# A change to a kernel

A Trainium2 kernel in raw Bass. Each change is traced through the code before it is run; then its result is given, and at the end why.

## The inputs

From the reference program:

~~~python
kernel_name = 'mk_adaln_d1_jaxref_r8_da27e5'
~~~

The reference program's inputs, by name, type and shape:

~~~text
L0_attn_x: float32 [32, 256, 128]
L0_attn_in_proj_w: float32 [256, 128]
L0_attn_in_proj_b: float32 [256]
L0_attn_conv_w: float32 [128, 1, 4]
L0_attn_conv_b: float32 [128]
L0_attn_A_log: float32 [128, 32]
L0_attn_B_w: float32 [32, 128]
L0_attn_B_b: float32 [32]
L0_attn_C_w: float32 [32, 128]
L0_attn_C_b: float32 [32]
L0_attn_dt_w: float32 [128, 128]
L0_attn_dt_b: float32 [128]
L0_attn_out_w: float32 [128, 128]
L0_attn_out_b: float32 [128]
L0_attn_ln_g: float32 [128]
L0_attn_ln_beta: float32 [128]
L0_ffn_Wg: float32 [128, 8]
L0_ffn_Wu: float32 [8, 128, 256]
L0_ffn_Wd: float32 [8, 256, 128]
L0_ffn_W1: float32 [128, 256]
L0_ffn_W2: float32 [256, 128]
L0_c: float32 [32, 128]
L0_wmod: float32 [128, 768]
~~~

## The kernel

This version passes the check below. Parts that the changes do not touch are left out, as marked.

~~~python
from contextlib import ExitStack
import numpy as np
import concourse.bass as bass
from concourse import mybir
F32 = mybir.dt.float32
BF16 = mybir.dt.bfloat16
U32 = mybir.dt.uint32
ALU = mybir.AluOpType
ACT = mybir.ActivationFunctionType
NB, L, D, N, K = 32, 256, 128, 32, 4
F, E, MOD = 256, 8, 6
P = 128
T = 16
TOK = T * NB
NT = TOK // P
SPT = P // NB
CH = L // T
BQ = P // N
BG = NB // BQ
HT = T // 2
COLS = P // NB
FT = F // P
EX = E + 1
ROWS = 32
HALVES = 2
HG = BG // HALVES
HBUF = 2
BATCHES, PER = 4, 4
TILES = (2 * TOK - E) // P + E
SIZES = [min(PER, TILES - m * PER) for m in range(BATCHES)]
SLOTS = TILES * P
SHARED = BATCHES
TAKES = 2
FAR = 1.0e9
CLIP, EPS = 10.0, 1e-5
DT_MIN, DT_MAX, DT_IN_MAX = 0.001, 0.2, 20.0
GATE_MIN = 0.25
UPS = [(2, SHARED), (8, 0), (9, 1), (12, 2), (13, 3)]
DECAYS_AT = [(0, 1, 0, 0, 4), (1, 1, 0, 4, 12), (2, 1, 0, 12, 14), (4, 1, 0, 14, 19), (5, 1, 0, 19, 23), (6, 1, 0, 23, N),
             (7, 0, 1, 0, 6), (8, 0, 1, 6, 10), (10, 0, 1, 10, 15), (11, 0, 1, 15, 22), (12, 0, 1, 22, 26), (14, 0, 1, 26, N)]
EXP_TABLE_AT = (4, 10, 14)
WORK = [
    (0, "a", "prep", "turn_next"), (0, "b", "prep", "xc"),
    (1, "a", "prep", "xc_next"), (1, "b", "moe", "down3"),
    (2, "a", "post", "turn_y"),
    (3, "a", "scan", "c1"), (3, "b", "prep", "z"),
# ... lines 47 to 59 left out
STAGES = ("norm", "prep", "scan", "post", "ffn", "moe")
LAG = {"norm": -2, "prep": -1, "scan": 0, "post": 1, "ffn": 2, "moe": 3}
USES = {s: sum(u[2] == s for u in WORK) for s in STAGES}
ROUNDS = range(-2, CH)
TAIL = ("down3", "turn_y", "proj", "turn2", "logits")
DENSE = (CH - 2, CH - 1)
ORDER = [(q, e) for q in DENSE for e in range(EX)]
def active(stage, c):
    return 0 <= c - LAG[stage] < CH
def work_before(c):
    return sum(USES[s] * min(max(c - LAG[s], 0), CH) for s in STAGES)
def work_count(name, c):
    if c == CH:
        return work_before(CH) + 1 + TAIL.index(name)
    n = 0
    for _, _, stage, use in WORK:
        n += active(stage, c)
        if use == name:
            return work_before(c) + n
    raise KeyError(name)
def up_place(m, c):
    return len(UPS) * (c - LAG["ffn"]) + [batch for _, batch in UPS].index(m)
def up_of(n):
    return UPS[n % len(UPS)][1], n // len(UPS) + LAG["ffn"]
def down_round(m, c):
    return c + (m == 3)
def weights_loaded(m, q):
    return 16 * (sum(SIZES[m % 2::2]) * q + sum(SIZES[m % 2:m + 1:2]))
def macros(body):
    for c in ROUNDS:
        body(c)
def adaln_block(nc, x, in_w, in_b, conv_w, conv_b, a_log, b_w, b_b, c_w, c_b, dt_w, dt_b, out_w, out_b,
                ln_g, ln_beta, wg, w_ffn, c_t, wmod, out, slots_in, slots_out):
    ctx = ExitStack()
    with ctx:
        def sb(name, shape, dt=F32):
            return ctx.enter_context(nc.sbuf_tensor(name, shape, dt))
        def ps(name, shape):
            return ctx.enter_context(nc.psum_tensor(name, shape, F32))
        def sem(name):
            return ctx.enter_context(nc.semaphore(name))
# ... lines 101 to 109 left out
        in_b_sb = sb("in_b_sb", [P, 2])
        conv_w_sb = sb("conv_w_sb", [P, K])
        conv_b_sb = sb("conv_b_sb", [P, 1])
        neg_a = sb("neg_a", [P, N])
# ... lines 114 to 139 left out
        h = sb("h", [P, NT + 1, D])
        h_res = sb("h_res", [P, 2, TOK])
        h_t = sb("h_t", [P, TOK + NB])
        xc = sb("xc", [P, (T + K - 1) * NB])
        cv = sb("cv", [P, TOK])
        xs = sb("xs", [P, TOK])
        z_act = sb("z_act", [P, 2, TOK])
        dt = sb("dt", [P, 2, TOK])
        dtx = sb("dtx", [P, TOK])
        scratch = sb("scratch", [P, TOK])
        dt_raw = scratch
        dtx_tok = sb("dtx_tok", [P, NT, D])
        b_tok = sb("b_tok", [P, NT, N])
        b_rows = sb("b_rows", [P, NT, ROWS // BQ, N, BQ])
        c_diag = sb("c_diag", [P, T * BG, NB])
        decay = sb("decay", [P, TOK // BQ, N, BQ])
        state = sb("state", [P, 2, BG * D])
        y_tok = sb("y_tok", [P, NT, D])
        yz = sb("yz", [P, TOK])
        o = sb("o", [P, NT, D])
        bn2 = sb("bn2", [P, NT, 6])
# ... lines 161 to 169 left out
        h2 = sb("h2", [P, NT, D])
        h2_t = sb("h2_t", [P, TOK])
        lg = sb("lg", [P, NT, E])
        top_v = sb("top_v", [P, NT, 8])
# ... lines 174 to 195 left out
        base = sb("base", [P, 2, NT, D])
        hid = sb("hid", [P, HBUF, FT, TOK])
        w_dense = decay[:, 0:E * (F + FT * D) // (N * BQ), :, :].rearrange("p g n b -> p (g n b)")\
            .rearrange("p (e f) -> p e f", e=E)
# ... lines 200 to 204 left out
        y_ps = ps("y_ps", [P, NT, D])
        up_ps = [ps(f"up_ps{f}", [P, TOK]) for f in range(FT)]
        work = ps("work", [P, TOK])
        params_in = sem("params_in")
        ffn_in = sem("ffn_in")
# ... lines 210 to 216 left out
        set_up = sem("set_up")
# ... lines 218 to 221 left out
        work_read = sem("work_read")
# ... lines 223 to 227 left out
        h_scaled = sem("h_scaled")
        h_done = sem("h_done")
        h_res_done = sem("h_res_done")
        conv_step = sem("conv_step")
        xs_done = sem("xs_done")
        dt_exp_done = sem("dt_exp_done")
# ... lines 234 to 286 left out
        block = ctx.enter_context(nc.Block())
        params = [(in_w_sb[:, :], in_w), (in_b_sb[:, :], in_b), (conv_w_sb[:, :], conv_w), (conv_b_sb[:, :], conv_b),
                  (neg_a[:, :], a_log), (b_w_sb[:, :], b_w), (b_b_row[:, :], b_b), (c_w_sb[:, :], c_w),
                  (c_b_col[:, :], c_b), (dt_w_sb[:, :], dt_w), (dt_b_sb[:, :], dt_b), (out_w_sb[:, :], out_w),
# ... lines 291 to 294 left out
        LOADS = 16 * (SPT + 1)
        MOVES = 16 * SPT
        GATHERS = 16 * TAKES * NT
        def rows(t):
            return slice(t * NB, (t + 1) * NB)
        def dense_bank(n, f):
            return up_ps[f][:, :] if n % 2 == 0 else scan_ps[:, 2 + f, :]
        def at_step(k):
            return [u[1:] for u in WORK if u[0] == k]
        @block.sync
        def _(sp):
            def load_x(q):
                for t in range(SPT):
                    sp.dma_start(x_in[rows(t), 0:NT, :], x_steps[q, t]).then_inc(x_loaded, 16)
                ahead = min(q + 1, CH - 1) if isinstance(q, int) else q + 1
                sp.dma_start(x_in[rows(0), NT, :], x_steps[ahead, 0][:, 0, :]).then_inc(x_loaded, 16)
# ... lines 311 to 322 left out
            def find_experts(q, m):
                return [sp.value_load(expert[0:1, q % 2, s:s + 1], min_val=0, max_val=E - 1)
                        for s in range(m * PER, m * PER + SIZES[m])]
            def load_weights(m, q, experts):
                if m < 2 and q >= 1:
                    sp.wait_ge(work_full, work_count(f"down{m + 2}", q + 1 + m))
                if m >= 2:
                    sp.wait_ge(work_full, work_count(f"down{m - 2}", q + 2))
                for u in range(SIZES[m]):
                    sp.dma_start(w_batch[:, m % 2, u, :],
                                 w_ffn[bass.ds(experts[m * PER + u] + 1, 1)].rearrange("o p f -> (o p) f"))\
                      .then_inc(w_loaded[m % 2], 16)
            def load_slots(m, q):
                if m < 2 and q >= 1:
                    sp.wait_ge(work_full, work_count(f"turnx{m + 2}", q + 1))
                if m >= 2:
                    sp.wait_ge(work_full, work_count(f"turnx{m - 2}", q + 2))
                sp.dma_start(xg[:, m % 2, 0:SIZES[m], :],
                             slots_in[q % 2][m * PER * P:(m * PER + SIZES[m]) * P, :].rearrange("(u p) d -> p u d", p=P))\
                  .then_inc(xg_loaded[m % 2], 16)
            def store_slots(m, q):
                sp.wait_ge(work_read, work_count(f"down{m}", down_round(m, q + 2)))
                if m < 2 and q >= 2:
                    sp.wait_ge(gathered, GATHERS * (q - 1))
                sp.dma_start(slots_out[q % 2][m * PER * P:(m * PER + SIZES[m]) * P, :].rearrange("(u p) d -> p u d", p=P),
                             yo[:, m % 2, 0:SIZES[m], :]).then_inc(yo_stored[m % 2], 16)
            def store_out(q):
                for t in range(SPT):
                    sp.dma_start(out_steps[q, t], base[rows(t), q % 2, :, :]).then_inc(stored, 16)
# ... lines 352 to 355 left out
                    store_slots(3, c - 3)
                if ffn:
                    q = c - 2
                    sp.wait_ge(expert_done, q + 1)
                    experts = find_experts(q, 0)
                    load_weights(0, q, experts)
                    experts += find_experts(q, 1)
                    sp.wait_ge(scattered, GATHERS * (q + 1))
                    load_slots(0, q)
                    load_slots(1, q)
                    load_weights(1, q, experts)
                    experts += find_experts(q, 2) + find_experts(q, 3)
                    load_slots(2, q)
                    load_slots(3, q)
                    load_weights(2, q, experts)
                    load_weights(3, q, experts)
                if scan:
                    if c >= 1:
                        sp.wait_ge(x2_step, 3 * c)
                    for t in range(SPT):
                        sp.dma_start(x_res[rows(t), :, :], x_steps[c, t]).then_inc(x_res_loaded, 16)
                if ffn:
                    store_slots(0, c - 2)
                    store_slots(1, c - 2)
                if c == CH - 1:
                    sp.wait_ge(decay_turned, HALVES * (T * c + SPT))
                    for e in range(E):
                        sp.dma_start(w_dense[:, e, :], w_ffn[e + 1]).then_inc(dense_in, 16)
                if 0 < c + 3 < CH:
                    sp.wait_ge(xn_done, (NT + 1) * (c + 3))
                    load_x(c + 3)
                if moe:
                    q = c - 3
                    sp.wait_ge(final_step, 2 * (q + 1))
                    store_out(q)
            macros(body)
            q = CH - 3
            store_slots(2, q)
            store_slots(3, q)
            sp.wait_ge(final_step, 2 * (q + 1))
            store_out(q)
            sp.wait_ge(stored, MOVES * (q + 1))
            sp.wait_ge(final_step, 2 * (q + 2))
            store_out(q + 1)
            sp.wait_ge(last_step, 2)
            store_out(q + 2)
            sp.wait_ge(stored, MOVES * CH)
        CONSTS = 3 + 1 + 3
        CLIPPED = 3 + 1 + 5 + E + 2 + E * PER + TILES + 1
        @block.gpsimd
        def _(pool):
            nc.gpsimd.memset(ident[:, :], 0.0).then_inc(ident_set, 1)
            nc.gpsimd.memset(row_mask[:, :], 0.0).then_inc(ident_set, 1)
            pool.wait_ge(ident_set, 2)
            nc.gpsimd.affine_select(out=ident[:, :], in_=ident[:, :], compare_op=ALU.not_equal, fill=1.0, base=0,
                                    pattern=[[-1, P]], channel_multiplier=1).then_inc(diag_set, 1)
            for i in range(P // ROWS):
                pool.wait_ge(diag_set, i + 1)
                nc.gpsimd.affine_select(out=row_mask[:, :], in_=row_mask[:, :], compare_op=ALU.not_equal, fill=1.0,
                                        base=-i * ROWS, pattern=[[-1, ROWS]], channel_multiplier=1).then_inc(diag_set, 1)
            pool.wait_ge(diag_set, P // ROWS + 1)
            nc.gpsimd.memset(ones[:, :], 1.0).then_inc(ident_set, 1)
            pool.wait_ge(ident_set, 3)
            nc.gpsimd.affine_select(out=tri[:, :], in_=ones[:, :], compare_op=ALU.is_gt, fill=0.0, base=0,
                                    pattern=[[1, P]], channel_multiplier=-1).then_inc(diag_set, 1)
            pool.wait_ge(set_up, CONSTS)
            def settle():
                pool.wait_ge(started, 1)
            def inverse_root(var, ve, rstd, n, mv_done, ve_done, rstd_done, q, per):
                pool.wait_ge(mv_done, per * (q + 1))
                nc.gpsimd.tensor_tensor(ve[:, :], var, eps_t[:, 0:1].broadcast_to([P, n]), ALU.add).then_inc(ve_done, 1)
                pool.wait_ge(ve_done, q + 1)
                nc.gpsimd.tensor_tensor(rstd[:, :], ve[:, :], minus_half[:, 0:1].broadcast_to([P, n]),
                                        ALU.pow).then_inc(rstd_done, 1)
            def b_tile(half, i, q):
                if i == 0:
                    pool.wait_ge(b_kept, q + 1)
                    if q >= 1:
                        pool.wait_ge(added, HALVES * (T * (q - 1) + HT * (half + 1)))
                j = 2 * half + i
                last = nc.gpsimd.tensor_tensor(
                    b_rows[:, j, :, :, :],
                    b_tok[:, j, :].unsqueeze(1).unsqueeze(3).broadcast_to([P, ROWS // BQ, N, BQ]),
                    row_mask[:, :].rearrange("p (a b) -> p a b", b=BQ).unsqueeze(2).broadcast_to([P, ROWS // BQ, N, BQ]),
                    ALU.mult)
                if i == 1:
                    last.then_inc(rows_done[half], 1)
            def gather(q, i, tiles=range(NT)):
                for j in tiles:
                    nc.gpsimd.indirect_dma_start(
                        yg[:, i, j, :], None, slots_out[q % 2][:, :],
                        bass.IndirectOffsetOnAxis(ap=place[:, q % 2, i * NT + j:i * NT + j + 1], axis=0))\
                      .then_inc(gathered, 16)
            def body(c):
                norm, prep, scan, post, ffn, moe = (active(s, c) for s in STAGES)
                later = not isinstance(c, int)
                for k in range(T):
                    if k == 0 and scan:
                        b_tile(1, 0, c)
                        b_tile(1, 1, c)
                    if k == 1 and prep:
                        q = c + 1
                        pool.wait_ge(work_read, work_count("xc", c))
                        if later or q >= 1:
                            pool.wait_ge(xs_done, q)
                        n = (K + K) * q
                        for tap in range(K):
                            dst = cv if tap == 0 else scratch
                            if tap == 1 and q >= 1:
                                pool.wait_ge(dt_done, q)
                            if tap >= 2:
                                pool.wait_ge(conv_step, n + 2 * tap - 1)
                            if tap == K - 1:
                                pool.wait_ge(work_read, work_count("xc_next", c))
                            nc.gpsimd.tensor_tensor(dst[:, :], xc[:, tap * NB:tap * NB + TOK],
                                                    conv_w_sb[:, tap:tap + 1].broadcast_to([P, TOK]), ALU.mult)\
                              .then_inc(conv_step, 1)
                            if tap >= 1:
                                pool.wait_ge(conv_step, n + 2 * tap)
                                nc.gpsimd.tensor_tensor(cv[:, :], cv[:, :], scratch[:, :], ALU.add).then_inc(conv_step, 1)
                        pool.wait_ge(conv_step, n + 2 * K - 1)
                        nc.gpsimd.tensor_tensor(xc[:, 0:2 * NB], xc[:, TOK:TOK + 2 * NB],
                                                zero_t[:, 0:1].broadcast_to([P, 2 * NB]), ALU.add).then_inc(conv_step, 1)
                    if k == 3 and ffn:
                        q = c - 2
                        pool.wait_ge(h2_step, 2 * (q + 1))
                        pool.wait_ge(place_done, q + 1)
                        if q == 0:
                            pool.wait_ge(zeroed, 64)
                        if q >= 2:
                            pool.wait_ge(xg_loaded[0], 32 * (q - 1))
                            pool.wait_ge(xg_loaded[1], 32 * (q - 1))
                        for i in range(TAKES):
                            for j in range(NT):
                                nc.gpsimd.indirect_dma_start(
                                    slots_in[q % 2][:, :],
                                    bass.IndirectOffsetOnAxis(ap=place[:, q % 2, i * NT + j:i * NT + j + 1], axis=0),
                                    h2[:, j, :], None).then_inc(scattered, 16)
                    if k == 5 and prep:
                        q = c + 1
                        if later or q >= 2:
                            pool.wait_ge(work_read, work_count("proj", c))
                        settle()
                        nc.gpsimd.tensor_tensor(h_res[:, q % 2, :].rearrange("p (j d) -> p j d", j=NT), h[:, 0:NT, :],
                                                out_b_row[:, :, :].broadcast_to([P, NT, D]), ALU.add).then_inc(h_res_done, 1)
                    if k == 6 and moe:
                        q = c - 3
                        pool.wait_ge(yo_stored[0], 32 * (q + 1))
                        pool.wait_ge(yo_stored[1], 32 * (q + 1))
                        if q >= 1:
                            pool.wait_ge(final_step, 2 * q)
                        gather(q, 0)
                        gather(q, 1, range(0, NT // 2))
                    if k == 7 and post:
                        q = c - 1
                        inverse_root(mv2[:, :, 1], ve2, rstd2, NT, mv2_done, ve2_done, rstd2_done, q, NT)
                    if k == 8 and moe:
                        gather(c - 3, 1, range(NT // 2, NT))
                    if k == 9 and ffn:
                        q = c - 2
                        pool.wait_ge(x2_step, 3 * (q + 1))
                        pool.wait_ge(base_step, 2 * q + 1)
                        nc.gpsimd.tensor_tensor(base[:, q % 2, :, :], base[:, q % 2, :, :], x2[:, :, :],
                                                ALU.add).then_inc(base_step, 1)
                    if k == 10:
                        if post:
                            q = c - 1
                            pool.wait_ge(on_done, NT * (q + 1))
                            nc.gpsimd.tensor_tensor(o[:, :, :], o[:, :, :], gate_g[:, :, :].broadcast_to([P, NT, D]),
                                                    ALU.mult).then_inc(x2_step, 1)
                            pool.wait_ge(x2_step, 3 * q + 1)
                            nc.gpsimd.tensor_tensor(o[:, :, :], o[:, :, :], gate_beta[:, :, :].broadcast_to([P, NT, D]),
                                                    ALU.add).then_inc(x2_step, 1)
                            pool.wait_ge(x2_step, 3 * q + 2)
                            pool.wait_ge(x_res_loaded, MOVES * (q + 1))
                            if q >= 1:
                                pool.wait_ge(base_step, 2 * q)
                                pool.wait_ge(n2_done, NT * q)
                            nc.gpsimd.tensor_tensor(x2[:, :, :], o[:, :, :], x_res[:, :, :], ALU.add).then_inc(x2_step, 1)
                    if k == 10 and norm:
                        inverse_root(mv1[:, :, 1], ve1, rstd1, NT + 1, mv1_done, ve1_done, rstd1_done, c + 2, NT + 1)
                    if k == 10 and prep:
                        b_tile(0, 0, c + 1)
                    if k == 11 and norm:
                        q = c + 2
                        if c == -2:
                            settle()
                        pool.wait_ge(xn_done, (NT + 1) * (q + 1))
                        nc.gpsimd.tensor_tensor(h[:, :, :], h[:, :, :], scale_a[:, :, :].broadcast_to([P, NT + 1, D]),
                                                ALU.mult).then_inc(h_scaled, 1)
                        pool.wait_ge(h_scaled, q + 1)
                        nc.gpsimd.tensor_tensor(h[:, :, :], h[:, :, :], shift_a[:, :, :].broadcast_to([P, NT + 1, D]),
                                                ALU.add).then_inc(h_done, 1)
                    if k == 11 and prep:
                        q = c + 1
                        pool.wait_ge(dt_done, q + 1)
                        if later or q >= 1:
                            pool.wait_ge(work_full, work_count("dtx1", c))
                        nc.gpsimd.tensor_tensor(dtx[:, :], dt[:, q % 2, :], xs[:, :], ALU.mult).then_inc(dtx_done, 1)
                    if k == 12 and post:
                        q = c - 1
                        inverse_root(mv3[:, :, 1], ve3, rstd3, NT, mv3_done, ve3_done, rstd3_done, q, NT)
                    if k == 12 and prep:
                        b_tile(0, 1, c + 1)
                    if k == 13:
                        if post:
                            q = c - 1
                            pool.wait_ge(n2_done, NT * (q + 1))
                            nc.gpsimd.tensor_tensor(h2[:, :, :], h2[:, :, :], scale_b[:, :, :].broadcast_to([P, NT, D]),
                                                    ALU.mult).then_inc(h2_step, 1)
                            pool.wait_ge(h2_step, 2 * q + 1)
                            nc.gpsimd.tensor_tensor(h2[:, :, :], h2[:, :, :], shift_b[:, :, :].broadcast_to([P, NT, D]),
                                                    ALU.add).then_inc(h2_step, 1)
                    if k == 15 and moe:
                        q = c - 3
                        pool.wait_ge(weighed, q + 1)
                        pool.wait_ge(base_step, 2 * (q + 1))
                        nc.gpsimd.tensor_tensor(yg[:, 0, :, :], yg[:, 0, :, :], gate_b[:, :, :].broadcast_to([P, NT, D]),
                                                ALU.mult).then_inc(final_step, 1)
                        pool.wait_ge(final_step, 2 * q + 1)
                        nc.gpsimd.tensor_tensor(base[:, q % 2, :, :], base[:, q % 2, :, :], yg[:, 0, :, :],
                                                ALU.add).then_inc(final_step, 1)
            macros(body)
            q = CH - 1
            pool.wait_ge(yo_stored[0], 32 * (q - 1))
            pool.wait_ge(yo_stored[1], 32 * (q - 1))
            pool.wait_ge(final_step, 2 * (q - 2))
            gather(q - 2, 0)
            pool.wait_ge(x2_step, 3 * q)
            pool.wait_ge(base_step, 2 * (q - 1) + 1)
            nc.gpsimd.tensor_tensor(base[:, (q - 1) % 2, :, :], base[:, (q - 1) % 2, :, :], x2[:, :, :],
                                    ALU.add).then_inc(base_step, 1)
            inverse_root(mv2[:, :, 1], ve2, rstd2, NT, mv2_done, ve2_done, rstd2_done, q, NT)
            pool.wait_ge(on_done, NT * (q + 1))
            nc.gpsimd.tensor_tensor(o[:, :, :], o[:, :, :], gate_g[:, :, :].broadcast_to([P, NT, D]),
                                    ALU.mult).then_inc(x2_step, 1)
# ... lines 592 to 625 left out
        def _(act):
# ... lines 627 to 630 left out
            nc.scalar.activation(cond[:, :], cond[:, :], ACT.Silu).then_inc(cond_ready, 1)
            act.wait_ge(set_up, CLIPPED)
            nc.scalar.activation(neg_a[:, :], neg_a[:, :], ACT.Exp).then_inc(a_exp, 1)
            act.wait_ge(started, 1)
            def settle():
                act.wait_ge(started, 1)
            def exp_table():
                act.preload_act_table_set("natural_log_exp_and_others")
            def full(name, c):
                act.wait_ge(work_full, work_count(name, c))
            def decays(half, q, n0, n1):
                if n0 == 0:
                    act.wait_ge(dt_done, q + 1)
                    if not isinstance(q, int) or q >= 1:
                        act.wait_ge(decay_turned, HALVES * (T * (q - 1) + HT * (half + 1)))
                for n in range(n0, n1):
                    tokens = slice(half * HT * NB, (half + 1) * HT * NB)
                    groups = slice(half * HT * BG, (half + 1) * HT * BG)
                    nc.scalar.activation(decay[:, groups, n, :], dt[:, q % 2, tokens].rearrange("p (g b) -> p g b", b=BQ), ACT.Exp,
                                         scale=neg_a[:, n:n + 1]).then_inc(decay_made[half], 1)
            def gelu(m, c):
                n = up_place(m, c)
                width = TOK if m == SHARED else SIZES[m] * P
                for f in range(FT):
                    act.wait_ge(up_done[f], n + 1)
                    if f == 0 and n >= HBUF:
                        old, at = up_of(n - HBUF)
                        act.wait_ge(work_full, work_count(f"down{old}", down_round(old, at)))
                    nc.scalar.activation(hid[:, n % HBUF, f, 0:width], up_ps[f][:, 0:width], ACT.Gelu).then_inc(gelu_done[f], 1)
            def keep_slots(m, c):
                full(f"turnx{m}", c)
                n = up_place(m, c)
                if n >= 1:
                    act.wait_ge(up_done[FT - 1], n)
                nc.scalar.activation(xg_t[:, 0:SIZES[m] * P], work[:, 0:SIZES[m] * P], ACT.Copy).then_inc(work_read, 1)
            def keep_down(m, c):
                full(f"down{m}", c)
                n = 2 * (c - (3 if m == 3 else 2)) + m // 2
                if n >= 1:
                    act.wait_ge(yo_stored[m % 2], 16 * n)
                nc.scalar.activation(yo[:, m % 2, 0:SIZES[m], :].rearrange("p u d -> p (u d)"), work[:, 0:SIZES[m] * D],
                                     ACT.Copy).then_inc(work_read, 1)
            def dtx_half(half, q):
                if not isinstance(q, int) or q >= 1:
                    act.wait_ge(added, HALVES * (T * (q - 1) + HT * (half + 1)))
                nc.scalar.activation(dtx_tok[:, 2 * half:2 * half + 2, :],
                                     work[:, 0:2 * D].rearrange("p (j d) -> p j d", d=D), ACT.Copy).then_inc(work_read, 1)
            def body(c):
                norm, prep, scan, post, ffn, moe = (active(s, c) for s in STAGES)
                for k in range(T):
# ... lines 681 to 686 left out
                    if k == 0 and prep:
                        full("turn_next", c)
                        nc.scalar.activation(h_t[:, TOK:], work[:, 0:NB], ACT.Copy).then_inc(work_read, 1)
                    if k == 1 and prep:
                        full("xc", c)
                        if c >= 0:
                            act.wait_ge(conv_step, 2 * K * (c + 1))
                        nc.scalar.activation(xc[:, 2 * NB:2 * NB + TOK], work[:, :], ACT.Identity,
                                             bias=in_b_sb[:, 0:1]).then_inc(work_read, 1)
                    if k == 2 and moe:
# ... lines 697 to 699 left out
                    if k == 3 and prep:
                        q = c + 1
                        act.wait_ge(conv_step, 2 * K * q + 2 * K - 1)
                        if q >= 1:
                            act.wait_ge(work_full, work_count("c1", c))
                            act.wait_ge(dtx_done, q)
                        for i in range(P // ROWS):
                            last = nc.scalar.activation(
                                xs[:, :].rearrange("p (j i s b) -> p i j s b", j=NT, i=P // ROWS, s=SPT)[:, i],
                                cv[:, :].rearrange("p (j s i b) -> p i j s b", j=NT, i=P // ROWS, s=SPT)[:, i],
                                ACT.Silu, bias=conv_b_sb[:, 0:1])
                        last.then_inc(xs_done, 1)
                    if k == 4 and prep:
                        q = c + 1
                        full("z", c)
                        if q >= 2:
                            act.wait_ge(work_read, work_count("turn_y", c))
                        settle()
                        nc.scalar.activation(z_act[:, q % 2, :], work[:, :], ACT.Silu,
                                             bias=in_b_sb[:, 1:2]).then_inc(work_read, 1)
# ... lines 720 to 755 left out
                    if k == 15 and norm:
                        full("turn", c)
                        nc.scalar.activation(h_t[:, 0:TOK], work[:, :], ACT.Copy).then_inc(work_read, 1)
                    if k in EXP_TABLE_AT and (prep or post or ffn):
                        exp_table()
# ... lines 761 to 764 left out
            def dense_gelus(n):
                if n == 0:
                    act.wait_ge(work_full, work_count("down2", CH - 1))
                elif n == 1:
                    act.wait_ge(work_full, work_count("down3", CH))
                else:
                    act.wait_ge(dense_full, n - 1)
                for f in range(FT):
                    act.wait_ge(dense_up[f], n + 1)
                    nc.scalar.activation(hid[:, n % HBUF, f, :], dense_bank(n, f), ACT.Gelu).then_inc(dense_gelu[f], 1)
            def gap(q):
                act.wait_ge(gap_done, q + 1)
                nc.scalar.activation(rt[:, 1, :], rt[:, 0, :], ACT.Exp).then_inc(gap_exp, 1)
# ... lines 778 to 792 left out
        def _(dve):
# ... lines 794 to 804 left out
            nc.vector.memset(zero_t[:, :], 0.0).then_inc(set_up, 1)
            nc.vector.memset(xc[:, 0:2 * NB], 0.0).then_inc(set_up, 1)
            nc.vector.memset(state[:, 1, :], 0.0).then_inc(set_up, 1)
            for e in range(E):
# ... lines 809 to 816 left out
            for i in range(TILES):
                nc.vector.memset(iota_s[:, i, :], float(i)).then_inc(set_up, 1)
            n += E * PER + TILES + 1
            def moments(src, bn, mv, tiles, mv_done):
                for j in range(tiles):
                    nc.vector.bn_stats(bn[:, j, :], src[:, j, :])
                nc.vector.drain()
                for j in range(tiles):
                    nc.vector.bn_aggr(mv[:, j, :], bn[:, j, :]).then_inc(mv_done, 1)
            def normalise(dst, src, mv, rstd, tiles, done):
                for j in range(tiles):
                    nc.vector.tensor_scalar(dst[:, j, :], src[:, j, :], mv[:, j, 0:1], rstd[:, j:j + 1],
                                            ALU.subtract, ALU.mult).then_inc(done, 1)
            dve.wait_ge(x_loaded, LOADS)
            moments(x_in, bn1, mv1, NT + 1, mv1_done)
            dve.wait_ge(params_in, 16 * len(params))
            nc.vector.tensor_scalar(neg_a[:, :], neg_a[:, :], -5.0, 2.0, ALU.max, ALU.min).then_inc(set_up, 1)
            dve.wait_ge(a_exp, 1)
            nc.vector.tensor_scalar(neg_a[:, :], neg_a[:, :], -1.0, None, ALU.mult).then_inc(set_up, 1)
            n += 1
            dve.wait_ge(rstd1_done, 1)
            normalise(h, x_in, mv1, rstd1, NT + 1, xn_done)
            dve.wait_ge(mod_ready, 1)
            sa, ca, ga, sb_ = (up_ps[0][:, i * D:(i + 1) * D] for i in range(4))
            cb, gb = (up_ps[1][:, i * D:(i + 1) * D] for i in range(2))
            nc.vector.tensor_copy(shift_a[:, 0, :], sa).then_inc(set_up, 1)
            nc.vector.tensor_scalar(scale_a[:, 0, :], ca, 1.0, None, ALU.add).then_inc(set_up, 1)
            nc.vector.tensor_copy(shift_b[:, 0, :], sb_).then_inc(set_up, 1)
            nc.vector.tensor_scalar(scale_b[:, 0, :], cb, 1.0, None, ALU.add).then_inc(set_up, 1)
            n += 4
            for g, dst in ((ga, gate_t[:, 3, :]), (gb, gate_b[:, 0, :])):
                dve.wait_ge(set_up, n)
                nc.vector.tensor_scalar(gate_t[:, 0, :], g, -1.0, None, ALU.mult).then_inc(set_up, 1)
                nc.vector.tensor_scalar(gate_t[:, 1, :], g, 0.0, 2.0, ALU.is_ge, ALU.mult).then_inc(set_up, 1)
                dve.wait_ge(set_up, n + 2)
                nc.vector.tensor_tensor(gate_t[:, 0, :], g, gate_t[:, 0, :], ALU.max).then_inc(set_up, 1)
                nc.vector.tensor_scalar(gate_t[:, 1, :], gate_t[:, 1, :], -1.0, None, ALU.add).then_inc(set_up, 1)
                dve.wait_ge(set_up, n + 4)
                nc.vector.scalar_tensor_tensor(out=dst, in0=gate_t[:, 0, :], scalar=GATE_MIN, in1=gate_t[:, 1, :],
                                               op0=ALU.max, op1=ALU.mult).then_inc(set_up, 1)
                n += 5
            dve.wait_ge(set_up, n)
            nc.vector.tensor_tensor(gate_g[:, 0, :], gate_t[:, 3, :], g_row[:, :], ALU.mult).then_inc(set_up, 1)
            dve.wait_ge(set_up, n + 1)
            nc.vector.tensor_tensor(gate_beta[:, 0, :], gate_t[:, 3, :], beta_row[:, :], ALU.mult).then_inc(started, 1)
            def settle():
                dve.wait_ge(started, 1)
            def full(name, c):
                dve.wait_ge(work_full, work_count(name, c))
            def c_diagonal(half):
                nc.vector.scalar_tensor_tensor(
                    out=c_diag[:, half * HT * BG:(half + 1) * HT * BG, 0:BQ],
                    in0=work[:, 0:HT * NB].rearrange("p (g b) -> p g b", b=BQ), scalar=c_b_col[:, 0:1],
                    in1=group_mask[:, :].unsqueeze(1).broadcast_to([P, HT * BG, BQ]),
                    op0=ALU.add, op1=ALU.mult).then_inc(work_read, 1)
            def half_of(i):
                return scan_ps[:, i * HG // 2:(i + 1) * HG // 2, 0:2 * D]
            def rows_of_state(k, i):
                return state[:, k % 2, i * HG * D:(i + 1) * HG * D].rearrange("p (a d) -> p a d", d=2 * D)
            def decay_state(k, c):
                n = T * c + k
                for i in range(HALVES):
                    dve.wait_ge(decay_turned, HALVES * n + i + 1)
                    if not isinstance(c, int) or n >= 1:
                        dve.wait_ge(state_done, HALVES * (n - 1) + i + 1)
                    nc.vector.tensor_tensor(half_of(i), half_of(i), rows_of_state(k + 1, i), ALU.mult).then_inc(decayed, 1)
            def clip_state(k, c):
                n = T * c + k
                for i in range(HALVES):
                    dve.wait_ge(added, HALVES * n + i + 1)
                    if i == 0 and (not isinstance(c, int) or n >= 2):
                        dve.wait_ge(y_done, n - 1)
                    nc.vector.tensor_scalar(rows_of_state(k, i), half_of(i), -CLIP, CLIP, ALU.max,
                                            ALU.min).then_inc(state_done, 1)
            def body(c):
                norm, prep, scan, post, ffn, moe = (active(s, c) for s in STAGES)
                for k in range(T):
                    if scan:
                        decay_state(k, c)
                    if k == 1 and ffn:
                        find_index(c - 2)
                    if k == 2 and ffn:
                        mark_taken(c - 2)
                    if k == 3 and ffn:
                        rank(c - 2)
                    if k == 4 and ffn:
                        find_experts(c - 2)
                    if k == 5 and prep:
                        q = c + 1
                        full("dt", c)
                        if q >= 1:
                            dve.wait_ge(dt_done, q)
                        nc.vector.tensor_scalar(dt_raw[:, :], work[:, :], dt_b_sb[:, 0:1], DT_IN_MAX, ALU.add,
                                                ALU.min).then_inc(work_read, 1)
                    if k == 6 and prep:
                        q = c + 1
                        dve.wait_ge(dt_log_done, q + 1)
                        if q >= 2:
                            dve.wait_ge(decay_made[1], N * (q - 1))
                            dve.wait_ge(dtx_done, q - 1)
                        nc.vector.tensor_scalar(dt[:, q % 2, :], dt_raw[:, :], DT_MIN, DT_MAX, ALU.max, ALU.min).then_inc(dt_done, 1)
                    if k == 6 and post:
# ... lines 919 to 921 left out
                        if q >= 1:
                            dve.wait_ge(x2_step, 3 * q)
                        settle()
                        nc.vector.tensor_tensor(o[:, :, :].rearrange("p j d -> p (j d)"), work[:, :],
                                                h_res[:, q % 2, :], ALU.add).then_inc(work_read, 1)
# ... lines 927 to 947 left out
                        nc.vector.sem_inc(work_read, 1)
                    if k == 9 and post:
                        q = c - 1
                        dve.wait_ge(rstd2_done, q + 1)
                        normalise(o, o, mv2, rstd2, NT, on_done)
                    if k == 10 and norm and c > -2:
                        dve.wait_ge(x_loaded, LOADS * (c + 3))
                        moments(x_in, bn1, mv1, NT + 1, mv1_done)
                    if k == 11 and norm and c > -2:
                        q = c + 2
                        dve.wait_ge(rstd1_done, q + 1)
                        if q >= 1:
                            dve.wait_ge(work_full, work_count("turn_next", c))
                            dve.wait_ge(h_res_done, q)
                        normalise(h, x_in, mv1, rstd1, NT + 1, xn_done)
                    if k == 12 and post:
                        q = c - 1
                        dve.wait_ge(x2_step, 3 * (q + 1))
                        moments(x2, bn3, mv3, NT, mv3_done)
                    if k == 13 and post:
                        q = c - 1
                        dve.wait_ge(rstd3_done, q + 1)
                        if q >= 1:
                            dve.wait_ge(work_full, work_count("turn2", c - 1))
                            dve.wait_ge(scattered, GATHERS * q)
                        normalise(h2, x2, mv3, rstd3, NT, n2_done)
                    if k == 14 and ffn:
                        share(c - 2)
                    if k == 14 and moe:
                        weigh_first(c - 3)
                    if k == 15 and moe:
                        weigh_second(c - 3)
                    if k == 15 and ffn:
                        keep_down(2, c)
                    if k == 0 and ffn:
                        full("logits", c - 1)
                        nc.vector.tensor_copy(lg[:, :, :], work[:, 0:NT * E].rearrange("p (j e) -> p j e", e=E))\
                          .then_inc(work_read, 1)
                    if scan:
                        clip_state(k, c)
                    if k == 0 and ffn:
                        find_top(c - 2)
                    if k == 1 and prep:
                        q = c + 1
                        full("xc_next", c)
                        if q >= 1:
                            dve.wait_ge(conv_step, 2 * K * q)
                        nc.vector.tensor_scalar(xc[:, 2 * NB + TOK:], work[:, 0:NB], in_b_sb[:, 0:1],
                                                edge[:, :, q], ALU.add, ALU.mult).then_inc(work_read, 1)
                    if k == 2 and ffn:
                        take_counts(c - 2)
                    if k == 2 and post:
                        q = c - 1
                        full("turn_y", c)
                        settle()
                        for j in range(NT):
                            tokens = slice(j * P, (j + 1) * P)
                            last = nc.vector.tensor_tensor(
                                yz[:, tokens].rearrange("p (s g b) -> p s g b", g=COLS, b=BQ),
                                work[:, tokens].rearrange("p (g s b) -> p s g b", g=COLS, b=BQ),
                                z_act[:, q % 2, tokens].rearrange("p (s g b) -> p s g b", g=COLS, b=BQ), ALU.mult)
                        last.then_inc(work_read, 1)
                    if k == 3 and scan:
                        full("c1", c)
                        if c >= 1:
                            dve.wait_ge(y_done, T * c)
                        c_diagonal(1)
                    if k == 10 and prep:
                        full("c0", c)
                        if c >= 0:
                            dve.wait_ge(y_done, T * c + HT)
                        else:
                            dve.wait_ge(diag_clear, 1)
                        c_diagonal(0)
            ROUTE = 4
            def keep_down(m, c):
                full(f"down{m}", c)
                n = 2 * (c - 2) + m // 2
                if n >= 1:
                    dve.wait_ge(yo_stored[m % 2], 16 * n)
                nc.vector.tensor_copy(yo[:, m % 2, :, :].rearrange("p u d -> p (u d)"), work[:, :]).then_inc(work_read, 1)
            def find_top(q):
                nc.vector.drain()
                for j in range(NT):
                    nc.vector.max(top_v[:, j, :], lg[:, j, :])
                nc.vector.drain()
                nc.vector.tensor_tensor(rt[:, 0, :], top_v[:, :, 1], top_v[:, :, 0], ALU.subtract).then_inc(gap_done, 1)
            def find_index(q):
                for j in range(NT):
                    nc.vector.max_index(top_i[:, j, :], top_v[:, j, :], lg[:, j, :]).then_inc(index_done, 1)
            def mark_taken(q):
                dve.wait_ge(index_done, NT * (q + 1))
                nc.vector.tensor_copy(top_f[:, :, :], top_i[:, :, 0:2]).then_inc(route_step, 1)
                dve.wait_ge(route_step, ROUTE * q + 1)
                if q >= 1:
                    dve.wait_ge(rank_made, q)
                for i in range(TAKES):
                    nc.vector.tensor_tensor(hot[:, i * NT:(i + 1) * NT, :], iota_e[:, :, :].broadcast_to([P, NT, E]),
                                            top_f[:, :, i:i + 1].broadcast_to([P, NT, E]), ALU.is_equal).then_inc(hot_done, 1)
            def share(q):
                dve.wait_ge(gap_exp, q + 1)
                n = ROUTE * q
                nc.vector.tensor_scalar(rt[:, 2, :], rt[:, 1, :], 1.0, None, ALU.add).then_inc(route_step, 1)
                dve.wait_ge(route_step, n + 2)
                nc.vector.reciprocal(shares[:, q % 2, 0, :], rt[:, 2, :]).then_inc(route_step, 1)
                dve.wait_ge(route_step, n + 3)
                nc.vector.tensor_tensor(shares[:, q % 2, 1, :], rt[:, 1, :], shares[:, q % 2, 0, :],
                                        ALU.mult).then_inc(route_step, 1)
            G = TAKES * NT
            RANK = 5
            def take_counts(q):
                dve.wait_ge(rank_made, q + 1)
                nc.vector.tensor_copy(counts[:, :, :], up_ps[1][:, 0:(G + 1) * E].rearrange("p (g e) -> p g e", e=E))\
                  .then_inc(rank_read, 1)
# ... lines 1062 to 1084 left out
            def find_experts(q):
                n = 2 * q
                nc.vector.tensor_tensor(beyond[:, :, :], ends[:, 1:E + 1].unsqueeze(1).broadcast_to([P, TILES, E]),
                                        iota_s[:, :, :].broadcast_to([P, TILES, E]), ALU.is_le).then_inc(expert_step, 1)
                dve.wait_ge(expert_step, n + 1)
                nc.vector.tensor_reduce(expert_f[:, :], beyond[:, :, :], mybir.AxisListType.X, ALU.add).then_inc(expert_step, 1)
                dve.wait_ge(expert_step, n + 2)
                if q >= 2:
                    dve.wait_ge(w_loaded[1], weights_loaded(BATCHES - 1, q - 2))
                nc.vector.tensor_scalar(expert[:, q % 2, :], expert_f[:, :], float(E - 1), None, ALU.min).then_inc(expert_done, 1)
            def weigh_first(q):
                dve.wait_ge(gathered, GATHERS * (q + 1))
                nc.vector.tensor_tensor(yg[:, 0, :, :], yg[:, 0, :, :],
                                        shares[:, q % 2, 0, :].unsqueeze(2).broadcast_to([P, NT, D]), ALU.mult)\
                  .then_inc(half_weighed, 1)
            def weigh_second(q):
                dve.wait_ge(half_weighed, q + 1)
                for j in range(NT):
                    last = nc.vector.scalar_tensor_tensor(
                        out=yg[:, 0, j, :], in0=yg[:, 1, j, :], scalar=shares[:, q % 2, 1, j:j + 1], in1=yg[:, 0, j, :],
                        op0=ALU.mult, op1=ALU.add)
                last.then_inc(weighed, 1)
            macros(body)
            def top(q):
                full("logits", q + 1)
                nc.vector.tensor_copy(lg[:, :, :], work[:, 0:NT * E].rearrange("p (j e) -> p j e", e=E)).then_inc(work_read, 1)
                find_top(q)
                find_index(q)
# ... lines 1113 to 1198 left out
        def _(pe):
# ... lines 1200 to 1204 left out
            def free_work(name, c):
                count = work_count(name, c) - 1
                if not isinstance(c, int) or count >= 1:
                    pe.wait_ge(work_read, count)
            def place_of(k, g):
                return k // SPT * P + g // 2 * ROWS + k % SPT * BG + g % 2 * BQ
# ... lines 1211 to 1241 left out
            def read_out(k, q):
# ... lines 1243 to 1251 left out
                for g in range(BG):
                    tile, place = g % COLS, k % SPT * (BG // COLS) + g // COLS
                    at = place_of(k, g) // BQ * NB - place * BQ
                    last = nc.tensor.matmul(y_ps[rows(tile), k // SPT, :], blocks[:, at:at + NB],
                                            state[:, k % 2, g * D:(g + 1) * D], start=(place == 0),
                                            stop=(place == NB // BQ - 1))
                last.then_inc(y_done, 1)
            def turn(src, tiles):
                for i, j in enumerate(tiles):
                    last = nc.tensor.transpose(work[:, i * P:(i + 1) * P], src(j), ident[:, :])
                return last
            def use(name, c):
# ... lines 1264 to 1268 left out
                elif name in ("c0", "c1"):
                    q = c + 1 if name == "c0" else c
                    pe.wait_ge(xs_done, q + 1)
                    half = int(name[-1]) * TOK // 2
                    last = nc.tensor.matmul(work[:, 0:TOK // 2], c_w_sb[:, :], xs[:, half:half + TOK // 2],
                                            start=True, stop=True)
                elif name == "turn":
                    pe.wait_ge(h_done, c + 3)
                    last = turn(lambda j: h[:, j, :], range(NT))
                elif name == "turn_next":
                    last = turn(lambda j: h[:, j, :], [NT])
                elif name == "xc":
                    last = nc.tensor.matmul(work[:, :], in_w_sb[:, 0:D], h_t[:, 0:TOK], start=True, stop=True)
                elif name == "xc_next":
                    last = nc.tensor.matmul(work[:, 0:NB], in_w_sb[:, 0:D], h_t[:, TOK:], start=True, stop=True)
                elif name == "z":
                    last = nc.tensor.matmul(work[:, :], in_w_sb[:, D:], h_t[:, 0:TOK], start=True, stop=True)
                elif name == "dt":
                    pe.wait_ge(xs_done, c + 2)
# ... lines 1288 to 1322 left out
            def uses(k, place, c):
                for where, stage, name in at_step(k):
                    if where == place and active(stage, c):
                        use(name, c)
# ... lines 1327 to 1432 left out
_INS = ["x", "in_w", "in_b", "conv_w", "conv_b", "a_log", "b_w", "b_b", "c_w", "c_b", "dt_w", "dt_b", "out_w",
        "out_b", "ln_g", "ln_beta", "wg", "w_ffn", "c_t", "wmod"]
def kernel(**inputs):
# ... lines 1436 to 1438 left out
    def rows_of(v):
        return np.broadcast_to(v, (P, v.shape[0]))
    laid = {
# ... lines 1442 to 1458 left out
        "w_ffn": np.concatenate([
            np.concatenate([g["ffn_W1"][None], g["ffn_Wu"]]),
            np.concatenate([g["ffn_W2"][None], g["ffn_Wd"]]).reshape(EX, FT, P, D).transpose(0, 2, 1, 3).reshape(EX, P, FT * D),
        ], axis=2),
        "c_t": np.tile(g["c"].T, (1, SPT)),
# ... lines 1464 to 1467 left out
    for name in _INS:
        a = np.ascontiguousarray(laid[name])
        arrays[f"in_{name}"] = a
        args.append(nc.dram_tensor(f"in_{name}", a.shape, mybir.dt.from_np(a.dtype), kind="ExternalInput").ap())
    args.append(nc.dram_tensor("out_y", (NB, L, D), F32, kind="ExternalOutput").ap())
    for name in ("slots_in", "slots_out"):
        args.append([nc.dram_tensor(f"{name}{i}", (SLOTS, D), F32, kind="Internal").ap() for i in range(2)])
# ... lines 1475 to 1478 left out
~~~

## The check

Each version is built for the chip and then run in the instruction-level simulator with its race detector on. The run must end, and the outputs must be finite and agree with the reference within bounds. A version can fail by a data race, a semaphore race, a deadlock, NaN or inf, wrong values, a read of memory that it has not written, or a refusal by the build. The simulator fills memory that was never written with NaN and refuses most reads of bytes that still belong to an earlier tile.

## Change 1, to the kernel above

~~~diff
--- before.py
+++ after.py
@@ -402,6 +402,7 @@
             sp.wait_ge(stored, MOVES * CH)
         CONSTS = 3 + 1 + 3
         CLIPPED = 3 + 1 + 5 + E + 2 + E * PER + TILES + 1
+        SCALED = CLIPPED + 3
         @block.gpsimd
         def _(pool):
             nc.gpsimd.memset(ident[:, :], 0.0).then_inc(ident_set, 1)
@@ -453,7 +454,7 @@
                     if k == 0 and scan:
                         b_tile(1, 0, c)
                         b_tile(1, 1, c)
-                    if k == 1 and prep:
+                    if k == 1 and prep and c >= 0:
                         q = c + 1
                         pool.wait_ge(work_read, work_count("xc", c))
                         if later or q >= 1:
@@ -539,7 +540,7 @@
                     if k == 11 and norm:
                         q = c + 2
                         if c == -2:
-                            settle()
+                            pool.wait_ge(set_up, SCALED)
                         pool.wait_ge(xn_done, (NT + 1) * (q + 1))
                         nc.gpsimd.tensor_tensor(h[:, :, :], h[:, :, :], scale_a[:, :, :].broadcast_to([P, NT + 1, D]),
                                                 ALU.mult).then_inc(h_scaled, 1)
@@ -863,6 +864,18 @@
                 dve.wait_ge(started, 1)
             def full(name, c):
                 dve.wait_ge(work_full, work_count(name, c))
+            def first_convolution():
+                dve.wait_ge(work_read, work_count("xc", -1))
+                nc.vector.tensor_scalar(cv[:, :], xc[:, 0:TOK], conv_w_sb[:, 0:1], None, ALU.mult).then_inc(conv_step, 1)
+                for tap in range(1, K):
+                    dve.wait_ge(conv_step, 2 * tap - 1)
+                    if tap == K - 1:
+                        dve.wait_ge(work_read, work_count("xc_next", -1))
+                    nc.vector.scalar_tensor_tensor(out=cv[:, :], in0=xc[:, tap * NB:tap * NB + TOK],
+                                                   scalar=conv_w_sb[:, tap:tap + 1], in1=cv[:, :],
+                                                   op0=ALU.mult, op1=ALU.add).then_inc(conv_step, 2)
+                dve.wait_ge(conv_step, 2 * K - 1)
+                nc.vector.tensor_scalar(xc[:, 0:2 * NB], xc[:, TOK:TOK + 2 * NB], 0.0, None, ALU.add).then_inc(conv_step, 1)
             def c_diagonal(half):
                 nc.vector.scalar_tensor_tensor(
                     out=c_diag[:, half * HT * BG:(half + 1) * HT * BG, 0:BQ],
@@ -994,6 +1007,8 @@
                             dve.wait_ge(conv_step, 2 * K * q)
                         nc.vector.tensor_scalar(xc[:, 2 * NB + TOK:], work[:, 0:NB], in_b_sb[:, 0:1],
                                                 edge[:, :, q], ALU.add, ALU.mult).then_inc(work_read, 1)
+                    if k == 1 and c == -1:
+                        first_convolution()
                     if k == 2 and ffn:
                         take_counts(c - 2)
                     if k == 2 and post:
~~~

### Trace

1. The hunks, in order.
   - `SCALED = CLIPPED + 3` adds a threshold on `set_up`.
   - The GpSimd convolution at `k == 1` gains `c >= 0`, so round -1 loses its GpSimd work on `xc`, `cv`, `scratch` and `conv_step`.
   - GpSimd at `k == 11`, `c == -2` waits `set_up >= SCALED` instead of `started >= 1` before it scales `h`.
   - `first_convolution()` is added on VectorE. It reads `xc` and `conv_w_sb`, writes `cv` and `xc[:, 0:2*NB]`, and adds to `conv_step`.
   - The call is placed at `k == 1`, `c == -1`, after the `xc_next` evacuation.

2. Is `SCALED` the right count? `CLIPPED` ends in `E * PER + TILES + 1`. VectorE adds the same amount with `n += E * PER + TILES + 1`, whose last 1 is the clip of `neg_a`. ScalarE relies on `CLIPPED` for that clip. The next `set_up` increments on VectorE are the negation of `neg_a` (CLIPPED+1), `shift_a` (CLIPPED+2) and `scale_a` (CLIPPED+3). The first `tensor_tensor` on `h` reads `scale_a` and the second reads `shift_a`. Both are therefore written at `SCALED`. The later increments come from the same VectorE queue, which the Trainium skill's TensorE page describes as strict FIFO, so none of them replaces an earlier one.

3. Can that wait block for ever? VectorE reaches `scale_a` after `a_exp`, `rstd1_done >= 1` and `mod_ready`. GpSimd issues its `inverse_root` at `k == 10`, before the wait at `k == 11`, so `rstd1_done` arrives. `a_exp` comes from ScalarE after `CLIPPED`, which VectorE has already given. Nothing printed makes these depend on `h_done`.

4. What else did the removed `settle()` protect on GpSimd? The next parameter-dependent read is `out_b_row` at `k == 5`, `c == -1`, and that block has its own `settle()`. The reads of `conv_w_sb` and `zero_t` now begin at `c == 0`, later. `gate_g` and `gate_beta` are read from `c == 1`, as are `scale_b` and `shift_b`. All follow the `k == 5` settle.

5. Can an earlier `h_done` let TensorE overwrite the modulation banks that VectorE is still reading in `up_ps[0]` and `up_ps[1]`? "turn" writes `work`, another PSUM tensor. ScalarE has run `act.wait_ge(started, 1)` before its rounds, so its copy of `work` into `h_t` comes after `started`, and `turn_next`, "xc" and all later uses follow that copy through `free_work`. The earlier transpose also needs `ident`, which GpSimd wrote before its `h_done`. The printed VectorE set-up reads no `work`. TensorE's own set-up lines 1200 to 1204 are left out.

6. Does `first_convolution` see written input? With NB=32 and TOK=512, `xc` is 608 wide.
   - Columns 0:64 are the VectorE memset, followed by several `set_up` waits on that queue.
   - Columns 64:576 are the ScalarE write counted by `work_count("xc", -1)`, waited first.
   - Columns 576:608 are VectorE's own `xc_next` write, just before the call.

   Tap 0 reads 0:512, tap 1 reads 32:544, tap 2 reads 64:576 and tap 3 reads 96:608. Only tap 3 touches 576:608, and it waits `work_count("xc_next", -1)`. The VectorE page warns that its drain does not make a same-engine read after write safe, and a wait that covers the write is there.

7. Can a different increment meet the two `work_read` waits? Before "xc_next" TensorE waits for its count minus one, so the "xc" increment precedes `full("xc_next", -1)`, which VectorE has passed. A later use cannot add before "xc_next" is itself read, by the same rule. Both waits are exact in order.

8. Is the `conv_step` arithmetic the same? Tap 0 gives 1; taps 1, 2 and 3 add 2 each, giving 3, 5 and 7; the final copy gives 8. The waits before taps 1, 2 and 3 are 1, 3 and 5, and before the copy 7. Each in-place use of `cv` thus follows its predecessor. The copy reads 512:576 and writes 0:64, disjoint ranges, after taps 0 and 1 have read their parts of 0:64.

9. ScalarE at `k == 3`, `c == -1` waits 2K·0+7 = 7, met only by tap 3, so `cv` is complete. At `c == 0` ScalarE waits 8 before writing `xc[64:576]`, and VectorE waits 8 before writing 576:608.

10. Does GpSimd at `c == 0` collide with the VectorE increments? With q=1 it first waits `work_read` for "xc" of round 0; ScalarE gives that only after `conv_step >= 8`, so 0:64 is visible and all of VectorE's increments, 8 in sum, have landed. Writing `cv` also waits `xs_done >= 1`. Its thresholds are 8+1, 8+2 and so on. For c=5, q=6, n=48, `conv_step` has 8 from VectorE and 40 from GpSimd. In the last prep round, c=14, q=15, n=120, it agrees again. Two engines increment this semaphore, but in ordered spans.

11. What did the removed round -1 block order for GpSimd? `scratch` is now first written by VectorE as `dt_raw`; GpSimd's first write to it waits `dt_done >= 1`. The `dtx` product reads `xs` after `dt_done >= 1`, which follows "dt", which follows `xs_done`. `h_res` needs only `h`, GpSimd's own result, and the settle.

12. Are the operands legal? `tensor_scalar` with a `[P, 1]` fp32 scalar and `scalar_tensor_tensor` with one scalar and two SBUF inputs all start at partition 0, in one quadrant, so the two-quadrant hazard does not arise. An output over its own `in1` stays element for element. Fused multiply and add keeps the values, with the same taps; `+ 0.0` copies.

13. Is `.then_inc(conv_step, 2)` legal on a VectorE instruction? The Trainium skill overview says that compute semaphores increment by 1. It names no refusal, and the other printed compute increments are all 1. The wording is a constraint that could be enforced by the build. The printed code shows no check that does so, and DMA increments carry an amount through the same call. This stays a residual risk rather than a shown fault.

14. Does VectorE stall in a cycle at the new place? It waits on ScalarE's "xc", which at `c == -1` needs only TensorE, and on its own work. ScalarE then waits 7, "dt" follows `xs_done`, and VectorE reaches `k == 5` after finishing the taps. No edge points back.

15. Forecast: the version should pass. The riskiest new access is the hand-over of `xc[:, 0:2*NB]` from VectorE to GpSimd at round 0, closed by `act.wait_ge(conv_step, 2 * K * (c + 1))` followed by the "xc" `work_read` wait. The increment of 2 is the main remaining doubt, and would show as a build refusal.

Verdict before the run: it passes the check (chance of passing: 83 in 100).

### Result

The version failed with a data race.

~~~text
RaceCondition: Single-core race (core 0)
READ(h) without proper synchronization with prior op WRITE(h) which is Pool instruction #18, but this READ is only synchronized with Pool instructions through #17.
Prior Instruction I-4058 :  PL TensorTensor wait:S[h_scaled]>=1 out=[dt.float32@h_set:[[640, 128], [1, 640]]] in=[dt.float32@h_set:[[640, 128], [1, 640]], dt.float32@shift_a_set:[[128, 128], [0, 5], [1, 128]]] op=AluOpType.add  update:S[h_done]++1
Current Instruction I-4060 :  PL TensorTensor wait:S[started]>=1 out=[dt.float32@h_res_set:[[1024, 128], [1, 512]]] in=[dt.float32@h_set:[[640, 128], [1, 512]], dt.float32@out_b_row_set:[[128, 128], [0, 4], [1, 128]]] op=AluOpType.add  update:S[h_res_done]++1
~~~

## Trying a fix

At `k == 5`, `c == -1`, GpSimd reads `h` (I-4060) to make `h_res`. Its predecessor, GpSimd instruction #18 (I-4058), adds `shift_a` into `h` and increments `h_done`. The read waits only `started >= 1`, and the message says it is synchronized through #17. VectorE increments `started` without needing #18, and consecutive Pool instructions are not ordered by program order alone. Before the change, the `k == 1` block waited for "xc" in `work_read`; that use follows "turn", which waits `h_done >= 1`. The new `c >= 0` skips this indirect wait in round -1. Step 11 wrongly called GpSimd's own result enough. The repair must order the read after `h_done >= q + 1`, locally, keeping the moved convolution. Later rounds retain the "xc" wait; no other printed GpSimd read shows this gap.

~~~diff
--- before.py
+++ after.py
@@ -497,4 +497,5 @@
                         if later or q >= 2:
                             pool.wait_ge(work_read, work_count("proj", c))
+                        pool.wait_ge(h_done, q + 1)
                         settle()
                         nc.gpsimd.tensor_tensor(h_res[:, q % 2, :].rearrange("p (j d) -> p j d", j=NT), h[:, 0:NT, :],
~~~

Block q gives `h_done` its increment q+1 in the preceding round, so the wait counts I-4058 in round -1 and cannot block for ever. The next `h_done` increment follows it on GpSimd. Later rounds already know this count through "xc". The remaining risk is another order that the earlier `SCALED` release lost in left-out TensorE set-up, or a fault in the moved convolution that this race hid; the printed waits close both. Chance of passing: 87 in 100.

The patched version passed the check.

The pass confirms that the `h_done` wait cures the race, though the patched version was not run on a chip. It gives up no part of the change; in later rounds the "xc" wait already implies this count. The forecast's "the printed waits close both" is too strong: printed waits cannot vouch for the left-out TensorE set-up lines. The simulator's pass shows no fault there. No printed line shows another place to mend.

## Why change 1 failed

The check refuses a GpSimd read of what an earlier GpSimd instruction wrote unless a wait, direct or through other engines, or an explicit drain orders the read after that write's completion; the message shows such a refusal. Before the change, ScalarE's copy into `h_t` linked "turn" to the "xc" wait.

On a chip the case is unclear. Both operands start at partition 0, so each Q7 core reads its own partitions, while the GPSIMD page's measured stale read concerns a different core.

The trace in hindsight. Step 11 went wrong. It asked what the removed block ordered, then closed with "`h_res` needs only `h`, GpSimd's own result, and the settle", treating queue order on GpSimd as completion. Step 6 had refused that inference for VectorE. Step 11 also never listed the dropped `pool.wait_ge(work_read, work_count("xc", c))` as a link to `h_done`.

The printed `h_scaled` wait between the two earlier operations on `h` showed that this kernel waits even between its own GpSimd instructions.

The `settle()` that the change removed at `k == 11`, which step 4 examined, came before both writes of `h`, so it could not have ordered this read. Step 15 repeated the error of step 11: it named `xc[:, 0:2*NB]` as the riskiest access and forecast a pass without looking at the read of `h`. Step 13's doubt did not decide the case: the patched version keeps `.then_inc(conv_step, 2)` and the build accepted it. The `conv_step` counts of step 8 recheck as stated. Step 10 names a threshold of 8+1 that the GpSimd code never waits for: its first is 8+2, before the first add. Nothing turned on that slip.

To carry over. When a block is removed from one engine for some rounds, list each wait it held and trace what that wait implied for later reads and writes on the same engine, including reads of that engine's own earlier output. On GpSimd, queue order and an unrelated `settle()` do not stand in, under this check, for a wait that follows the producer's completion, directly or through other engines.
